# Router logits of the last layer norm in the attention loop recast as column-tiled matmuls with a pick matmul, and the head-pair transposes moved earlier in the trip on TensorE and VectorE

A Trainium2 kernel in raw Bass, reviewed for correctness before it was run.

## The reference

~~~python
import numpy as np
import jax
import jax.numpy as jnp
def _softmax(x, axis=-1):
    return jax.nn.softmax(x, axis=axis)
def _gelu(x):
    return jax.nn.gelu(x, approximate=True)
def _silu(x):
    return jax.nn.silu(x)
def _sigmoid(x):
    return jax.nn.sigmoid(x)
def _layernorm(x, axis=-1, eps=1e-05):
    m = jnp.mean(x, axis=axis, keepdims=True)
    v = jnp.var(x, axis=axis, keepdims=True)
    return (x - m) / jnp.sqrt(v + eps)
def _scatter_add(tgt, idx, src, axis=0):
    return tgt.at[idx].add(src)
def _segment_sum(src, seg, n):
    return jax.ops.segment_sum(src, seg, n)
kernel_name = 'mk_macaron_d1_jaxref_r8_7b8864'
def setup_inputs(seed: int=0):
    np.random.seed(seed)
    _w = jnp.asarray
    def _L0_attn_setup():
        import jax, jax.numpy as jnp
        import numpy as np
        B, S, E, H, G = (2, 256, 256, 16, 4)
        D = E // H
        key = jax.random.key(seed)
        ks = jax.random.split(key, 7)
        scale = 1.0 / np.sqrt(E)
        x = jax.random.normal(ks[0], (B, S, E), dtype=jnp.float32)
        Wq = jax.random.normal(ks[1], (H, E, D), dtype=jnp.float32) * scale
        bq = jax.random.normal(ks[2], (H, D), dtype=jnp.float32) * 0.02
        Wk = jax.random.normal(ks[3], (G, E, D), dtype=jnp.float32) * scale
        bk = jax.random.normal(ks[4], (G, D), dtype=jnp.float32) * 0.02
        Wv = jax.random.normal(ks[5], (G, E, D), dtype=jnp.float32) * scale
        bv = jax.random.normal(ks[6], (G, D), dtype=jnp.float32) * 0.02
        return {'x': x, 'Wq': Wq, 'bq': bq, 'Wk': Wk, 'bk': bk, 'Wv': Wv, 'bv': bv}
    _L0_attn_in = _L0_attn_setup()
    def _L0_ffn_setup():
        import jax, jax.numpy as jnp
        import numpy as np
        H, I, E = (256, 512, 8)
        B, S = (2, 256)
        key = jax.random.key(seed)
        ks = jax.random.split(key, 5)
        scale = 0.02
        return {'hidden_states': jax.random.normal(ks[0], (B, S, H), dtype=jnp.float32), 'router_w': jax.random.normal(ks[1], (H, E), dtype=jnp.float32) * scale, 'gate_w': jax.random.normal(ks[2], (E, H, I), dtype=jnp.float32) * scale, 'up_w': jax.random.normal(ks[3], (E, H, I), dtype=jnp.float32) * scale, 'down_w': jax.random.normal(ks[4], (E, I, H), dtype=jnp.float32) * scale}
    _L0_ffn_in = _L0_ffn_setup()
    _d = {'L0_attn_x': _L0_attn_in['x'], 'L0_attn_Wq': _L0_attn_in['Wq'], 'L0_attn_bq': _L0_attn_in['bq'], 'L0_attn_Wk': _L0_attn_in['Wk'], 'L0_attn_bk': _L0_attn_in['bk'], 'L0_attn_Wv': _L0_attn_in['Wv'], 'L0_attn_bv': _L0_attn_in['bv'], 'L0_ffn_router_w': _L0_ffn_in['router_w'], 'L0_ffn_gate_w': _L0_ffn_in['gate_w'], 'L0_ffn_up_w': _L0_ffn_in['up_w'], 'L0_ffn_down_w': _L0_ffn_in['down_w']}
    _x0 = _d['L0_attn_x']
    _d['L0_attn_x'] = jax.random.normal(jax.random.fold_in(jax.random.key(seed), 1), (8, 256, 256), dtype=_x0.dtype)
    del _x0
    return _d
def reference(L0_attn_x, L0_attn_Wq, L0_attn_bq, L0_attn_Wk, L0_attn_bk, L0_attn_Wv, L0_attn_bv, L0_ffn_router_w, L0_ffn_gate_w, L0_ffn_up_w, L0_ffn_down_w):
    def _L0_attn_ref(x, Wq, bq, Wk, bk, Wv, bv):
        import jax, jax.numpy as jnp
        import numpy as np
        B, S, E, H, G = (2, 256, 256, 16, 4)
        D = E // H
        h, e, d = Wq.shape
        g = Wk.shape[0]
        per = h // g
        s = x.shape[1]
        q = jnp.einsum('bse,hed->bhsd', x, Wq) + bq[None, :, None, :]
        kg = jnp.einsum('bse,ged->bgsd', x, Wk) + bk[None, :, None, :]
        vg = jnp.einsum('bse,ged->bgsd', x, Wv) + bv[None, :, None, :]
        k = jnp.repeat(kg, per, axis=1)
        v = jnp.repeat(vg, per, axis=1)
        scores = jnp.einsum('bhqd,bhkd->bhqk', q, k) * (1.0 / np.sqrt(d))
        causal = jnp.triu(jnp.ones((s, s), dtype=bool), k=1)
        scores = jnp.where(causal[None, None, :, :], -jnp.inf, scores)
        attn = jax.nn.softmax(scores, axis=-1)
        out = jnp.einsum('bhqk,bhkd->bhqd', attn, v)
        return out.transpose(0, 2, 1, 3).reshape(x.shape[0], s, h * d)
    def _L0_ffn_ref(hidden_states, router_w, gate_w, up_w, down_w):
        import jax, jax.numpy as jnp
        import numpy as np
        H, I, E = (256, 512, 8)
        B, S = (2, 256)
        hidden_shape = hidden_states.shape
        x = hidden_states.reshape(-1, hidden_shape[-1])
        route = jax.nn.sigmoid(x @ router_w)
        max_ind = jnp.argmax(route, axis=1)
        max_prob = jnp.take_along_axis(route, max_ind[:, None], axis=1)
        out = jnp.zeros_like(x)
        num_experts = gate_w.shape[0]
        for e in range(num_experts):
            mask = (max_ind == e)[:, None]
            h = jax.nn.silu(x @ gate_w[e]) * (x @ up_w[e])
            out = out + jnp.where(mask, h @ down_w[e], 0.0)
        out = out * max_prob
        return out.reshape(hidden_shape)
    x = L0_attn_x
    x = x + 0.5 * _L0_ffn_ref(_layernorm(x, axis=-1), L0_ffn_router_w, L0_ffn_gate_w, L0_ffn_up_w, L0_ffn_down_w)
    x = x + _L0_attn_ref(_layernorm(x, axis=-1), L0_attn_Wq, L0_attn_bq, L0_attn_Wk, L0_attn_bk, L0_attn_Wv, L0_attn_bv)
    x = x + 0.5 * _L0_ffn_ref(_layernorm(x, axis=-1), L0_ffn_router_w, L0_ffn_gate_w, L0_ffn_up_w, L0_ffn_down_w)
    return x
_drawn_inputs = setup_inputs
def setup_inputs(seed=0):
    import zlib
    import numpy as np
    out = dict(_drawn_inputs(seed))
    spreads = {}
    factors = {'L0_attn_bq': 8.0,
     'L0_attn_bk': 8.0,
     'L0_ffn_router_w': 4.376,
     'L0_ffn_gate_w': 4.08,
     'L0_ffn_up_w': 4.045,
     'L0_ffn_down_w': 4.043}
    for name, (base, spread) in spreads.items():
        noise = np.random.default_rng([zlib.crc32(name.encode()), seed]).standard_normal(out[name].shape)
        drawn = base * np.exp(spread * noise) if base else spread * noise
        out[name] = jnp.asarray(drawn.astype(out[name].dtype))
    for name, factor in factors.items():
        out[name] = (out[name] * factor).astype(out[name].dtype)
    return out
~~~

## The kernel before

This version passed the check below.

Parts that the change does not touch are left out, as marked.

~~~python
from contextlib import ExitStack
import concourse.bass as bass
import numpy as np
from concourse import mybir
F32 = mybir.dt.float32
BF16 = mybir.dt.bfloat16
I32 = mybir.dt.int32
ALU = mybir.AluOpType
ACT = mybir.ActivationFunctionType
AX = mybir.AxisListType
P = 128
B, S, H = 8, 256, 256
T = B * S
NT = T // P
C = H // P
TB = S // P
NE, I = 8, 512
IC = I // P
BA = 5
TA = TB * BA
NO = 14
SUB = 32
NQ = P // SUB
NP = 2 * NE + 1
MIX = 15
NSB = NE + NO
NS = 2 * NE + NO
WE = 3 * C * I
NH, NG, D = 16, 4, 16
HG = NH // NG
PAD = 2 * T
EPS = 1e-5
RSQRT_MAGIC = float(0x5F3759DF)
NEG = -1e30
Q_PART = (0, 0, 0, 2, 1, 1)
K_PART = (2, 1, 0, 0, 0, 1)
KROWS = len(Q_PART) * D
EARLY = 3
WARM = 10
WARM_ARM = 8
WARM_REST = 6
DOUBLE = 5
FIRST_HALF = 2 * NG
AHEAD = NG + 3
SCORES = 3 * NG + 3
WARM_FRONT = 7
WARM_WAIT = 12
WARM_RANKS = 3
WARM_LAST = 9
PHASE_TILES = ((0, TA), (TA, NT))
NV = 11
XG, OB, QB, VB = NE, 4, 3, 4
FIRST_B = (6, 6)
FIRST = 5
STAGE = 8
SLOTS = 4
LOGIT_BANK = (3, 0, 0)
LOGIT_ROUNDS = ((0, 4), (4, 5), (5, 8))
SIDE = (0, 2)
SLOT_STEP = (5, 6)
FINAL = B - 1
NQV = 4
QW = 64
NQB = S // QW
LATE = NH // 4 * B - 7
PAIRS = NG // 2
LATE_PAIR = (LATE + 1) // 2
CONST = {"ident": P, "desc": NE, "lower": NE * NE, "srow": NSB, "base": NE, "end": NE, "over": NE, "prow": 1, "pick": 2 * P // 4}
CONST_AT = dict(zip(CONST, np.cumsum([0] + list(CONST.values())[:-1]).tolist()))
CONST_N = sum(CONST.values())
CONSTB = {"identb": P, "before": P, "ones": P, "iota": P, "toks": NT * 2, "mask": 2 * P}
CONSTB_AT = dict(zip(CONSTB, np.cumsum([0] + list(CONSTB.values())[:-1]).tolist()))
CONSTB_N = sum(CONSTB.values())
# ... lines 74 to 91 left out
def constants():
# ... lines 93 to 118 left out
    put(b, CONSTB_AT, "mask", np.tile(np.where(half[None, :] > half[:, None], NEG, 0.0), (P // QW, 2 * P // QW)))
    return f, b
def macaron(nc, x, wq, bq, wkv, bk, bv, router, wall, constf, constb, onerow,
            out):
    with ExitStack() as ctx:
        def sb(name, shape, dt=F32):
            return ctx.enter_context(nc.sbuf_tensor(name, shape, dt))
        def sem(name):
            return ctx.enter_context(nc.semaphore(name))
        def dram(name, shape, dt=F32):
            return nc.dram_tensor(name, shape, dt).ap()
# ... lines 130 to 132 left out
        W = sb("W", [P, NE * WE])
# ... lines 134 to 176 left out
        J = sb("J", [P, NT, NSB], BF16)
        R1 = sb("R1", [P, NT, P], BF16)
        JV = sb("JV", [P, 2 * 3 * S], BF16)
# ... lines 180 to 224 left out
        V = sb("V", [P, VB, TB, NG, 2 * D])
# ... lines 226 to 231 left out
        OT = sb("OT", [P, 4, S])
# ... lines 233 to 237 left out
        bank = [ctx.enter_context(nc.psum_tensor(f"bank{i}", [P, 512], F32)) for i in range(8)]
        bankm = bank[6][:, 0:P].bitcast(BF16)
        def cst(name):
            return cf[:, CONST_AT[name]:CONST_AT[name] + CONST[name]]
        def cstb(name):
# ... lines 243 to 319 left out
        a_ot = sem("a_ot")
        a_x3 = sem("a_x3")
        s_sw = sem("s_sw")
        s_fin = [sem(f"s_fin{l}") for l in range(2)]
# ... lines 324 to 328 left out
        LN_GROUPS = (((0, BA), (BA, B)), ((0, 1), (1, 2), (2, 5)))
# ... lines 330 to 412 left out
        def round_stats_done(b, seen):
            nc.vector.wait_ge(a_x3, PAIRS * B if b == FINAL else PAIRS * b)
            for t in range(TB * (b - 1), NT if b == FINAL else TB * b):
                mark(nc.vector.bn_stats(bn[:, t, :], xt[:, t, :]), seen)
# ... lines 417 to 421 left out
        def aggregated(b):
            return sum(len(round_tiles(i)) for i in (*range(B - 1), FINAL) if i <= b)
        def round_guess(b, eng, count, seen):
            eng.wait_ge(s_st[2], aggregated(b))
# ... lines 426 to 454 left out
        def ln_transpose(k, b, ps):
# ... lines 456 to 459 left out
            else:
                nc.tensor.wait_ge(a_x3, PAIRS * (b + 1))
            src = xn[:, b % 2] if k == 1 else xt[:, TB * b:TB * b + TB]
            o = ps[:].rearrange("p (c s) -> p c s", c=C)
# ... lines 464 to 468 left out
        def ln_evacuate(k, b, ps):
            nc.scalar.wait_ge(s_xp[k], b + 1)
            dst = xnT[:, b % 2] if k < 2 else xnrT[:]
            nc.scalar.copy(dst, ps[:].rearrange("p (c s) -> p c s", c=C)).then_inc(s_xs[k], 1)
        def centre_pe():
            pe = nc.tensor
# ... lines 475 to 479 left out
        def centre_dve():
            v = nc.vector
            v.wait_ge(s_wc, 1)
            v.tensor_tensor(wrc[:], wr[:], bank[5][:, 0:NE].unsqueeze(1).to_broadcast([P, C, NE]),
                            ALU.subtract).then_inc(s_wc, 1)
            v.wait_ge(s_wc, 2)
            v.wait_ge(s_const, 1)
            v.tensor_copy(wide[:, :, 0, 0:NE], wrc[:]).then_inc(s_wc, 1)
        def spread_router(p):
            p.wait_ge(s_wc, 3)
            for q in range(1, SLOTS):
                p.tensor_copy(wide[:, :, q, NE * q:NE * q + NE], wrc[:]).then_inc(s_wc, 1)
        def round_of(b):
            return next(i for i, (b0, b1) in enumerate(LOGIT_ROUNDS) if b0 <= b < b1)
        def logits_first(b):
            pe = nc.tensor
            i = round_of(b)
            b0, b1 = LOGIT_ROUNDS[i]
            pe.wait_ge(s_xs[0], b + 1)
            if b == 0:
                pe.wait_ge(s_wc, 3)
            elif i == 0:
                pe.wait_ge(s_wc, 3 + b)
            if b == b0 and i == 2:
                pe.wait_ge(s_lc, i)
            for c in range(C):
                for t in range(TB):
                    j = TB * c + t
                    last = pe.matmul(bank[LOGIT_BANK[i]][32 * j:32 * j + 32, 0:P], wide[:, c, b - b0, :],
                                     xnT[:, b % 2, c, t * P:(t + 1) * P], start=(b == b0), stop=(b == b1 - 1),
                                     tile_position=(0, 32 * j))
            last.then_inc(s_lt, 1)
        def logits_turn(i):
            a = nc.scalar
            a.wait_ge(s_lt, LOGIT_ROUNDS[i][1])
            if i == 2:
                a.wait_ge(s_lp[0], 1)
            a.copy(turned[:, i % 2, 0:P], bank[LOGIT_BANK[i]][:, 0:P]).then_inc(s_lc, 1)
        def logits_pick(i):
            pe = nc.tensor
            b0, b1 = LOGIT_ROUNDS[i]
            pe.wait_ge(s_lc, i + 1)
            n = TB * NE
            pe.matmul(bank[4 if i < 2 else 3][:, n * b0:n * b1], turned[:, i % 2, 0:P], cst("pick")[:, 0:n * (b1 - b0)],
                      start=True, stop=True).then_inc(s_lp[0], 1)
        def logits(b, ps):
            pe = nc.tensor
            pe.wait_ge(s_xs[2], b + 1)
            for i in range(TB):
                for c in range(C):
                    last = pe.matmul(ps[:, i * NE:(i + 1) * NE], xnrT[:, c, i * P:(i + 1) * P],
                                     wrc[:, c, :], start=(c == 0), stop=(c == C - 1))
            last.then_inc(s_lp[1], 1)
        def logits_copy(b, ps):
            a = nc.scalar
            a.wait_ge(s_lp[1], b + 1)
            a.copy(lg[:, TB * b:TB * b + TB], ps[:, 0:TB * NE].rearrange("p (t e) -> p t e", e=NE)).then_inc(s_ls, 1)
        def route_scale(l, phase):
            v = nc.vector
            t0, t1 = PHASE_TILES[phase]
            if l == 0:
                v.wait_ge(s_lp[0], 2 + phase)
                v.wait_ge(s_rs[0], phase + 1)
                raw = bank[(4, 3)[phase]][:, t0 * NE:t1 * NE].rearrange("p (t e) -> p t e", e=NE)
            else:
                v.wait_ge(s_ls, t1 // TB)
                v.wait_ge(s_rs[2], (t1 // TB + 1, FINAL + 1)[phase])
                raw = lg[:, t0:t1]
            v.tensor_tensor(sg[:, t0:t1], raw, rsf[:, t0:t1].unsqueeze(2).to_broadcast([P, t1 - t0, NE]),
                            ALU.mult).then_inc(s_sg[l], 1)
        def route_exp(l, phase):
            a = nc.scalar
            t0, t1 = PHASE_TILES[phase]
            a.wait_ge(s_sg[l], phase + 1)
            a.activation(sg[:, t0:t1], sg[:, t0:t1], ACT.Exp, scale=-1.0).then_inc(s_ex[l], 1)
        def rows_written(eng, phase):
            if phase == 0:
                eng.wait_ge(s_rowa, 16 * BA)
            else:
                eng.wait_ge(s_rowb, 16 * (B - BA))
        def write_rows(eng, b):
            eng.wait_ge(a_x3, PAIRS * (b + 1))
            eng.dma_start(rows[S * b:S * b + S, :].rearrange("(t p) f -> p t f", p=P),
                          xt[:, TB * b:TB * b + TB, :]).then_inc(s_rowa if b < BA else s_rowb, 16)
        def route_choice(l, phase, seen, parts=(0, 1, 2)):
            v = nc.vector
            t0, t1 = PHASE_TILES[phase]
            n = t1 - t0
            sgt, eqt, pmt, payt, prt, valst = (a[:, t0:t1] for a in (sg, eq, pm, pay, pr, vals))
            mxt = payt[:, :, 0]
            desc = cst("desc").unsqueeze(1).to_broadcast([P, n, NE])
            if 0 in parts:
                mark(v.tensor_copy(payt[:, :, 1], mv[:, t0:t1, 0]), seen)
# ... lines 573 to 607 left out
        def slots(l, phase, seen, ps):
# ... lines 609 to 615 left out
            v.tensor_scalar(gidx[:, j0:j0 + n], tf[:, 0:n], float((TA * P, T)[phase] - 1), None,
                            ALU.min).then_inc(done, 1)
            v.tensor_copy(sidx[:, j0:j0 + n], tf[:, 0:n]).then_inc(done, 1)
            msj = ms[:, :, j0:j0 + n]
# ... lines 620 to 624 left out
        def rest_places(l, seen, ranks):
# ... lines 626 to 629 left out
            mark(v.tensor_tensor(rk[:, TA:NT], ranks[:, TA * NE:P].rearrange("p (t e) -> p t e", e=NE),
                                 na[:, 0, :].unsqueeze(1).to_broadcast([P, NT - TA, NE]), ALU.add), seen)
            link(v.tensor_scalar(bt[:, 3, :], na[:, 0, :], float(P), None, ALU.min), seen)
            link(v.tensor_tensor(rem[:, 0, :], na[:, 1, :], bt[:, 3, :], ALU.subtract), seen)
            mark(v.tensor_tensor(bt[:, 2, :], cst("base"), bt[:, 3, :], ALU.subtract), seen)
            lower = cst("lower").rearrange("p (e f) -> p e f", e=NE)
            link(v.tensor_scalar(no[:], rem[:, 0, :], float(P), float(SUB - 1 - P), ALU.max, ALU.add), seen)
            link(v.tensor_scalar(no[:], no[:], SUB.bit_length() - 1, None, ALU.arith_shift_right), seen)
            link(v.tensor_tensor(lw[:], no[:].unsqueeze(1).to_broadcast([P, NE, NE]), lower, ALU.mult), seen)
            link(v.tensor_reduce(bt[:, 0, :], lw[:], AX.X, ALU.add), seen)
            link(v.tensor_tensor(bt[:, 1, :], bt[:, 0, :], no[:], ALU.add), seen)
            mark(v.scalar_tensor_tensor(out=bt[:, 3, :], in0=bt[:, 0, :], scalar=float(SUB), in1=cst("over"),
                                        op0=ALU.mult, op1=ALU.add), seen)
            mark(v.tensor_scalar(bt[:, 4, :], bt[:, 0, :], float(NQ), None, ALU.min), seen)
            link(v.tensor_scalar(bt[:, 5, :], bt[:, 1, :], float(NQ), None, ALU.min), seen)
            link(v.tensor_tensor(bt[:, 5, :], bt[:, 5, :], bt[:, 4, :], ALU.subtract), seen)
            link(v.scalar_tensor_tensor(out=rem[:, 1, :], in0=bt[:, 5, :], scalar=-float(SUB), in1=rem[:, 0, :],
                                        op0=ALU.mult, op1=ALU.add), seen)
            link(v.tensor_scalar(tl[:], rem[:, 1, :], float(P), -1.0, ALU.max, ALU.add), seen)
            link(v.tensor_scalar(tl[:], tl[:], P.bit_length() - 1, None, ALU.arith_shift_right), seen)
            mark(v.scalar_tensor_tensor(out=bt[:, 6, :], in0=bt[:, 5, :], scalar=float(SUB), in1=cst("end"),
                                        op0=ALU.mult, op1=ALU.add), seen)
            mark(v.tensor_tensor(bt[:, 7, :], bt[:, 5, :], bt[:, 0, :], ALU.add), seen)
# ... lines 653 to 658 left out
        def rest_positions(l, seen):
# ... lines 660 to 662 left out
            link(v.tensor_tensor(rk[:], rk[:], by_expert(bt[:, 2, :]), ALU.add), seen)
            link(v.tensor_tensor(rg[:], rk[:], by_expert(cst("end")), ALU.is_ge), seen)
            mark(v.tensor_tensor(sg[:], rk[:], by_expert(bt[:, 6, :]), ALU.is_ge), seen)
            link(v.tensor_tensor(rg[:], rg[:], by_expert(bt[:, 3, :]), ALU.mult), seen)
# ... lines 667 to 678 left out
        def rest_onehots(l):
            v = nc.vector
            v.tensor_tensor(J[:], jt[:].unsqueeze(2).to_broadcast([P, NT, NSB]),
                            cst("srow")[:, 0:NSB].unsqueeze(1).to_broadcast([P, NT, NSB]),
                            ALU.is_equal).then_inc(s_jj[l], 1)
            h = NT // 2
# ... lines 685 to 696 left out
        def rest_experts(l, seen):
            v = nc.vector
            link(v.tensor_tensor(eq4[:], bt[:, 1, :].unsqueeze(1).to_broadcast([P, NQ, NE]),
                                 cst("srow")[:, 0:NQ].unsqueeze(2).to_broadcast([P, NQ, NE]), ALU.is_le), seen)
            link(v.tensor_reduce(ef4[:, 0, :], eq4[:], AX.X, ALU.add), seen)
            link(v.tensor_scalar(ef4[:, 1, :], ef4[:, 0, :], float(NE - 1), float(P), ALU.min, ALU.mult), seen)
            v.tensor_scalar(widx[:], ef4[:, 1, :], cst("prow"), None, ALU.add).then_inc(s_us[l], 1)
            n = NO - 1
            link(v.tensor_tensor(eg[:], bt[0:1, 4, :].unsqueeze(1).to_broadcast([1, n, NE]),
                                 cst("srow")[0:1, 0:n].unsqueeze(2).to_broadcast([1, n, NE]), ALU.is_le), seen)
            link(v.tensor_reduce(ef[:, 0, :], eg[:], AX.X, ALU.add), seen)
            link(v.tensor_scalar(ef[:, 1, :], ef[:, 0, :], float(NE - 1), float(WE), ALU.min, ALU.mult), seen)
            v.tensor_copy(eoff[:, 0:n], ef[:, 1, :]).then_inc(s_us[l], 1)
            v.tensor_copy(eoff[:, n:n + 1], bt[0:1, 4, NE - 1:NE]).then_inc(s_us[l], 1)
        def warm(n=WARM, ps=bank[3]):
            for i in range(n):
                nc.tensor.matmul(ps[:], identb, cb[:, 0:4 * P], start=True, stop=True)
        def first_ranks_pe(l, ranks, counts):
            pe = nc.tensor
# ... lines 716 to 718 left out
            o2 = oh[:].rearrange("p t e -> p (t e)")[:, 0:n]
            pe.matmul(ranks[:, 0:n], cstb("before"), o2, start=True, stop=False)
            for s in range(1, TA):
                last = pe.matmul(ranks[:, s * NE:n], cstb("ones"), o2[:, 0:n - s * NE],
# ... lines 723 to 738 left out
        def rest_ranks_pe(l, ranks):
# ... lines 740 to 742 left out
            o2 = oh[:].rearrange("p t e -> p (t e)")[:, TA * NE:]
            pe.matmul(ranks[:, TA * NE:P], cstb("before"), o2, start=True, stop=False)
            for s in range(1, NT - TA):
                pe.matmul(ranks[:, TA * NE + s * NE:P], cstb("ones"), o2[:, 0:n - s * NE],
# ... lines 747 to 988 left out
        def ffn_act(l):
            a = nc.scalar
            def copy_tile(n):
                a.wait_ge(f_xp[l], n + 1)
                if n >= 2:
                    a.wait_ge(f_up[l], n - 1)
                a.copy(xT[:, n % 2], bank[5][:, 0:H].rearrange("p (c s) -> p c s", c=C)).then_inc(f_xs[l], 1)
            def copy_hidden(n):
                a.wait_ge(f_hp[l], mixed_before(n) + 1)
                a.wait_ge(f_y[l], n - 1)
                a.copy(hT[:, n % 2], bank[4][:].rearrange("p (i s) -> p i s", i=IC)).then_inc(f_hs[l], 1)
            def gate(n):
                a.wait_ge(f_gp[l], n + 1)
# ... lines 1002 to 1121 left out
        def a_proj_q(b, ps=(bank[7], bank[7]), halves=(0, 1)):
            pe = nc.tensor
            if 0 in halves:
                pe.wait_ge(s_xs[1], b + 1)
            for m in halves:
                for c in range(C):
# ... lines 1128 to 1135 left out
        def a_vt_act(b, ps=bank[6]):
            a = nc.scalar
            a.wait_ge(a_kv, b + 1)
            if b >= 1:
                a.wait_ge(a_vp, b)
            a.copy(vT[NG * D:P], ps[NG * D:P, 0:S]).then_inc(a_vt, 1)
        def a_vt_pe(b, ps=bank[6]):
            nc.tensor.wait_ge(a_vt, b + 1)
# ... lines 1144 to 1148 left out
        def a_split_act(b, ps=(bank[7], bank[7])):
# ... lines 1150 to 1152 left out
            for m in range(2):
                a.wait_ge(a_q, 2 * b + (m + 1 if ps[0] is not ps[1] else 2))
                last = a.activation(q32[:, :, m, :], ps[m][:, m * S:(m + 1) * S].rearrange("p (i q) -> p i q", i=NQB),
                                    ACT.Identity, bias=bq_s[:, m:m + 1])
            last.then_inc(a_q32, 1)
        def a_split_act2(b):
            a_high_q(b)
            a_high_k(b)
        def a_high_q(b):
            a = nc.scalar
            if b >= 2:
                a.wait_ge(a_qs[(b - 2) % QB], stacks_written(b - 2))
            a.wait_ge(a_q32, b + 1)
            a.copy(qp[:, b % 2, 0], q32[:]).then_inc(a_qh, 1)
        def a_high_k(b):
            a = nc.scalar
            a.wait_ge(a_k32, b + 1)
            a.copy(kp[:, b % 2, 0], k32[:]).then_inc(a_qh, 1)
        def a_split_act3(b):
            a = nc.scalar
            a.wait_ge(a_qr, 2 * b + 1)
            a.copy(qp[:, b % 2, 1], qr[:]).then_inc(a_qm, 1)
            a.wait_ge(a_qr, 2 * b + 2)
            a.copy(kp[:, b % 2, 1], kr[:]).then_inc(a_qm, 1)
        def a_split_dve(b, ps=bank[6]):
            a_split_k(b, ps)
# ... lines 1179 to 1239 left out
        def stacks_written(b):
            n = 16 * (len(Q_PART) + len(K_PART))
            return n * (b // QB) + (16 * len(Q_PART) if b % QB == 0 else n)
        def a_max_row(sp, b):
            r = b % QB
            sp.wait_ge(a_ms, b + 1)
            sp.dma_start(Qs[KROWS:KROWS + 1, r].rearrange("o h i n -> o (h i n)"), mT[:]).then_inc(a_mq[r], 16)
        def a_max_pe(n):
# ... lines 1248 to 1251 left out
            if n == 0:
                pe.wait_ge(s_plain, 16 * (1 + K_PART.count(1)))
                pe.wait_ge(a_qa, 16 * (len(Q_PART) + len(K_PART) - K_PART.count(1)))
            elif n == FIRST_HALF or b > 0 and g == 0 and u == 0:
                pe.wait_ge(a_qs[r], stacks_written(b))
# ... lines 1257 to 1266 left out
            pe.matmul(o[:].rearrange("p (h k) -> p h k", h=2)[:, :, diagonal], identb,
                      cstb("mask")[:, 0:2 * w].rearrange("p (h k) -> p h k", h=2),
                      start=False, stop=True).then_inc(a_a, 1)
        def a_max_dve(n):
            v = nc.vector
# ... lines 1272 to 1295 left out
        def a_scores(n, u):
# ... lines 1297 to 1304 left out
            for h in range(2):
                o = bank[u][:, h * S:(h + 1) * S].rearrange("p (m i q) -> p i m q", m=2, i=2)
                last = pe.matmul(o, Ks[0:KROWS + 1, r, g, k0:k0 + P],
                                 Qs[0:KROWS + 1, r, 2 * g + h, i0:i0 + 2].rearrange("p i (m q) -> p i m q", m=2),
                                 start=True, stop=True)
            last.then_inc(a_st, 1)
        def a_exp(n, u):
# ... lines 1312 to 1324 left out
        def a_values(n):
# ... lines 1326 to 1333 left out
            for h in range(HG):
                pe.matmul(bank[5][32 * h:32 * h + 32, c0:c0 + S].rearrange("p (u q) -> p u q", u=2),
                          V[:, b % VB, 0, g, :], early[:, h], start=True, stop=False, tile_position=(0, 32 * h))
            for h in range(HG):
                last = pe.matmul(bank[5][32 * h:32 * h + 32, c0 + P:c0 + S], V[:, b % VB, 1, g, :],
                                 PT[:, n % 2, 1024 + h * P:1024 + (h + 1) * P], start=False, stop=True,
                                 tile_position=(0, 32 * h))
            last.then_inc(a_o, 1)
        def a_values_copy(n):
            a = nc.scalar
            a.wait_ge(a_o, n + 1)
            if n >= 4:
                a.wait_ge(a_ot, n // 2 - 1)
            a.copy(OT[:, n % 4, :], bank[5][:, (n % 2) * S:(n % 2) * S + S]).then_inc(a_os, 1)
        def heads_bank(k):
            return bank[3] if k >= LATE_PAIR and k % 2 else bank[7]
        def a_heads_pe(k):
            pe = nc.tensor
            pe.wait_ge(a_os, 2 * k + 2)
            if k > LATE_PAIR:
                pe.wait_ge(a_x3, k - 1)
            elif k == LATE_PAIR:
                pe.wait_ge(a_am, 3 * NG * B)
                pe.wait_ge(a_x3, k - 1)
            elif k >= 1:
                pe.wait_ge(a_x3, k)
            for i in range(TB):
                for m in range(2):
# ... lines 1362 to 1364 left out
        def heads(k):
            return heads_bank(k)[:].rearrange("p (t h d) -> p t h d", t=TB, h=2 * HG)
        def a_heads_sum(k, seen):
            nc.vector.wait_ge(a_ot, k + 1)
            mark(nc.vector.reciprocal(rc[:], heads(k)[:, :, :, D]), seen)
# ... lines 1370 to 1373 left out
        def a_heads_add(k, seen):
# ... lines 1375 to 1377 left out
            xs = xt[:, TB * b:TB * b + TB, w * m:w * (m + 1)]
            nc.vector.tensor_tensor(xs, xs, at[:], ALU.add).then_inc(a_x3, 1)
        def owners(n):
            v = nc.vector
# ... lines 1382 to 1400 left out
        def attention_pe():
# ... lines 1402 to 1416 left out
            a_proj_kv(1, PRO_KV[1])
            ln_transpose(1, 2, PRO_T[2])
            warm(2, bank[0])
            pe.wait_ge(s_one, 16)
            for n in range(3 * AHEAD):
                a_max_pe(n)
                if n == 0:
                    a_vt_pe(1, PRO_KV[1])
                if n == 2:
                    pe.wait_ge(a_q32, 1)
                    a_proj_q(2, PRO_Q[2], (0,))
                if n == 4:
                    a_proj_q(2, PRO_Q[2], (1,))
                if n == 6:
                    pe.wait_ge(a_v, 1)
                    pe.wait_ge(a_k32, 1)
                    a_proj_kv(2, PRO_KV[2])
                if 3 * NG - 2 <= n < SCORES:
                    warm(2, bank[0])
                if n == 3 * NG - 1:
                    a_neg_pe(0)
                if n == 3 * NG + 1:
                    a_vt_pe(2, PRO_KV[2])
                    pe.wait_ge(a_q32, 3)
                    ln_transpose(1, 3, PRO_T[3])
                if n == SCORES:
                    warm(3, bank[0])
                    pe.wait_ge(a_v, 3)
                    for i in range(3):
                        a_scores(0, i)
            for n in range(NG * B):
                b, g = divmod(n, NG)
                if n + 1 < NG * B:
                    a_scores(n + 1, 0)
                for c in chunks(n, 0):
                    a_max_pe(c)
                if n + 1 < NG * B:
                    a_scores(n + 1, 1)
                if g == 1 and b + 3 < B:
                    a_vt_pe(b + 3)
                if g == 2 and b >= 1:
                    pe.wait_ge(a_ms, min(b + 2, B))
                    if b >= 2:
                        pe.wait_ge(s_ls, b - 1)
                    ln_transpose(2, b - 1, bank[6])
                if g == 3 and b >= 1:
                    logits(b - 1, bank[6])
                for c in chunks(n, 1):
                    a_max_pe(c)
                if n + 1 < NG * B:
                    a_scores(n + 1, 2)
                if g == 1:
                    if b >= 2:
                        pe.wait_ge(s_ls, b - 1)
                    pe.wait_ge(a_v, min(b + 4, B))
                    if b + 1 < B:
                        a_neg_pe(b + 1)
                a_values(n)
                for c in chunks(n, 2):
                    a_max_pe(c)
                if g == 0 and b + 3 < B:
                    if n >= 2:
                        pe.wait_ge(a_x3, n // 2 - 1)
                    a_proj_q(b + 3)
                    a_proj_kv(b + 3)
                if g == 0 and b == B - 3:
                    pe.wait_ge(s_ls, b - 1)
                    warm(5, bank[6])
                if n == LATE + 2:
                    warm(WARM_RANKS, bank[4])
                    first_ranks_pe(1, bank[4], bank[4][:, P:])
                if n == LATE + 4:
                    first_slots_pe(1, bank[4][:, P:])
                if n >= 2 and n % 2 == 0:
                    pe.wait_ge(a_q32, min(b + 4, B))
                    a_heads_pe(n // 2 - 1)
                if g == 3 and b + 4 < B:
                    pe.wait_ge(a_ms, b + 2)
                    if b >= 1:
                        pe.wait_ge(s_ls, b)
                    ln_transpose(1, b + 4, bank[6])
            a_heads_pe(PAIRS * B - 1)
            pe.wait_ge(s_ls, B - 1)
            warm(WARM_LAST, bank[2])
            ffn_pe(1)
        PRO_T = (bank[6], bank[0], bank[6], bank[7])
        PRO_Q = ((bank[7], bank[4]), (bank[1], bank[1]), (bank[7], bank[7]))
        PRO_KV = (bank[5], bank[2], bank[5])
        @block.sync
        def _(sp):
            for b in range(B):
                sp.dma_start(xt[:, TB * b:TB * b + TB, :],
                             x[S * b:S * b + S, :].rearrange("(t p) f -> p t f", p=P)).then_inc(s_x[b], 16)
            def load_expert(e):
                n = WE // 3
                for m in range(3):
                    sp.dma_start(W[:, e * WE + m * n:e * WE + (m + 1) * n],
                                 wall[e * P:(e + 1) * P, m * n:(m + 1) * n]).then_inc(s_w[e], 16)
            for e in range(EARLY):
                load_expert(e)
            for e in range(EARLY, NE):
                sp.wait_ge(s_pace, e - EARLY + 1)
                load_expert(e)
            for dst, src in ((wq_s[:], wq.rearrange("(c p) e -> p c e", p=P)),
                             (wkv_s[:], wkv.rearrange("(c p) e -> p c e", p=P)),
                             (bq_s[:], bq), (bk_s[:], bk), (bv_s[:], bv)):
                sp.dma_start(dst, src).then_inc(s_aw, 16)
            sp.wait_ge(s_most, 1)
            sp.wait_ge(f_up[0], MIX + 1)
            for b in range(B):
                if b == 1:
                    sp.wait_ge(s_fin[0], 1)
# ... lines 1529 to 1591 left out
        def _(a):
# ... lines 1593 to 1595 left out
            for b in range(B):
                if b >= 2:
                    a.wait_ge(s_lt, b - 1)
                ln_evacuate(0, b, bank[6 + b % 2])
                if b == BA - 1:
# ... lines 1601 to 1606 left out
            ln_evacuate(1, 0, PRO_T[0])
            a_split_act(0, PRO_Q[0])
            a_high_q(0)
            a_vt_act(0, PRO_KV[0])
            a_high_k(0)
            a_split_act3(0)
            a_stack_k(a, 0, 0)
            ln_evacuate(1, 1, PRO_T[1])
            a_split_act(1, PRO_Q[1])
            a_vt_act(1, PRO_KV[1])
            ln_evacuate(1, 2, PRO_T[2])
            a_high_q(1)
            a_high_k(1)
            a_split_act3(1)
            a_stack_k(a, 1, 0)
            a_split_act(2, PRO_Q[2])
            a_keys_act(2, PRO_KV[2])
            a_high_q(2)
            a_high_k(2)
            a_vt_act(2, PRO_KV[2])
            a_split_act3(2)
            ln_evacuate(1, 3, PRO_T[3])
            for u in range(3):
                a_exp(0, u)
            for n in range(NG * B):
                b, g = divmod(n, NG)
                more = n + 1 < NG * B
                prep = b + 3 < B
                if more:
                    a_exp(n + 1, 0)
                if prep and g == 1:
                    a_split_act2(b + 3)
                if prep and g == 2:
                    a_split_act3(b + 3)
                if more:
                    a_exp(n + 1, 1)
                    a_exp(n + 1, 2)
                if g == 2 and b >= 1:
                    ln_evacuate(2, b - 1, bank[6])
                    write_rows(a, b - 1)
                a_values_copy(n)
                if prep and g == 0:
                    a_split_act(b + 3)
                    a_vt_act(b + 3)
                if g == 3 and b >= 1:
                    logits_copy(b - 1, bank[6])
                if n == LATE:
                    route_exp(1, 0)
                if g == 3 and b + 4 < B:
                    ln_evacuate(1, b + 4, bank[6])
            write_rows(a, B - 1)
            ffn_act(1)
        @block.vector
        def _(v):
            seen = [0]
            v.memset(R1[:, 0:4, :], 0.0).then_inc(s_zero, 1)
            v.memset(avg, 1.0 / H).then_inc(s_zero, 1)
            for t in range(*tiles(0, 0)):
                ln_sums(0, t, seen)
                if t == 1:
                    centre_dve()
            ln_stats(0, 0, seen)
            ln_newton(0, 0, seen, v)
            route_scale(0, 0)
            t0, t1 = tiles(0, 1)
            ln_sums(0, t0, seen)
            v.wait_ge(s_cb, 16)
            route_choice(0, 0, seen)
            first_values(0, seen)
            first_ranks(0, seen, bank[5])
            ln_sums(0, t0 + 1, seen)
            slots(0, 0, seen, bank[1])
            for t in range(t0 + 2, t1):
                ln_sums(0, t, seen)
            ln_stats(0, 1, seen)
            normalise(0, 0)
            ln_newton(0, 1, seen, v)
            normalise(0, 1)
            route_scale(0, 1)
            route_choice(0, 1, seen)
            ffn_dve(0, seen)
            rest_dve(seen)
            for t in range(*tiles(1, 0)):
                ln_sums(1, t, seen)
            ln_stats(1, 0, seen)
            ln_newton(1, 0, seen, v)
            ln_apply(0)
            for t in range(*tiles(1, 1)):
                ln_sums(1, t, seen)
            ln_stats(1, 1, seen)
            t0, t1 = tiles(1, 2)
            for t in range(t0, t1 - TB):
                ln_sums(1, t, seen)
            a_split_k(0, PRO_KV[0])
            a_rest_q(0)
            a_rest_k(0)
            a_split_dve3(0)
            ln_apply(1)
            for t in range(t1 - TB, t1):
                ln_sums(1, t, seen)
            ln_stats(1, 2, seen)
            v.wait_ge(s_const, 3)
            a_split_v(0, PRO_KV[0])
            ln_newton(1, 2, seen, v)
            ln_apply(2)
            a_split_k(1, PRO_KV[1])
            for n in range(3 * AHEAD):
                a_max_dve(n)
                if n == 3 * NG - 1:
                    a_neg_dve(0)
                    a_neg_copy(0)
                    a_split_v(1, PRO_KV[1])
                    ln_apply(3)
                if n == 3 * NG:
                    a_split_v(2, PRO_KV[2])
            for n in range(NG * B):
                b, g = divmod(n, NG)
                prep = b + 3 < B
                if g == 1 and prep:
                    a_split_k(b + 3)
                pair = n >= 3 and n % 2 == 1
                if pair:
                    a_heads_sum(n // 2 - 1, seen)
                for c in chunks(n, 0):
                    a_max_dve(c)
                if pair:
                    a_heads_div(n // 2 - 1, seen)
                if g == 2 and 1 <= b < B - 2:
                    round_stats_done(b, seen)
                if g == 1 and prep:
                    a_split_v(b + 3)
                if pair:
                    a_heads_add(n // 2 - 1, seen)
                for c in chunks(n, 1):
                    a_max_dve(c)
                if g == 2 and b < B - 2:
                    round_aggr(b, seen)
                if g == 1 and prep:
                    a_split_dve2(b + 3)
                if g == 1 and b + 1 < B:
                    a_neg_copy(b + 1)
                for c in chunks(n, 2):
                    a_max_dve(c)
                if g == 0 and b + 1 < B:
                    a_neg_dve(b + 1)
                if g == 0 and b + 5 < B:
                    round_stats_next(b, seen)
                if n == LATE:
                    route_scale(1, 0)
                    round_stats(B - 2, seen)
                if n == LATE + 1:
                    route_choice(1, 0, seen, (0, 1))
                if n == LATE + 2:
                    route_choice(1, 0, seen, (2,))
                    first_values(1, seen)
                if n == LATE + 3:
                    first_ranks(1, seen, bank[4])
                if n == LATE + 5:
                    slots(1, 0, seen, bank[4][:, P:])
            a_heads_sum(PAIRS * B - 1, seen)
            a_heads_div(PAIRS * B - 1, seen)
            a_heads_add(PAIRS * B - 1, seen)
            ffn_dve(1, seen)
        @block.tensor
        def _(pe):
            pe.wait_ge(s_zero, 1)
            for i in range(WARM_FRONT):
                pe.matmul(bank[3][:], R1[:, 0, :], R1[:, 0:4, :].rearrange("p t r -> p (t r)"), start=True, stop=True)
            pe.wait_ge(s_cf, 16)
            for b in range(B):
                if b >= 2:
                    pe.wait_ge(s_xs[0], b - 1)
                ln_transpose(0, b, bank[6 + b % 2])
                if b == 0:
# ... lines 1781 to 1798 left out
def kernel(**inputs):
# ... lines 1800 to 1821 left out
    args = [nc.dram_tensor(n, v.shape, mybir.dt.from_np(v.dtype), kind="ExternalInput").ap()
            for n, v in arrays.items()]
    out = nc.dram_tensor("out", (T, H), F32, kind="ExternalOutput").ap()
# ... lines 1825 to 1828 left out
~~~

## The change

The second FFN's router logits previously used 128-column stationary loads of the tokens for only eight output columns. They are now formed with the small router weight as the stationary operand, in four 32-column tiles of the array. ScalarE copies the result out and one matmul with the existing `pick` constant sums the two halves and turns them back to token-major. The head-pair transposes and their division and residual add move from the end of one trip and the following odd trip into the early part of the even trip, so the residual is ready sooner and TensorE waits less.

~~~diff
--- before.py
+++ after.py
@@ -529,8 +529,26 @@
                 for c in range(C):
                     last = pe.matmul(ps[:, i * NE:(i + 1) * NE], xnrT[:, c, i * P:(i + 1) * P],
                                      wrc[:, c, :], start=(c == 0), stop=(c == C - 1))
             last.then_inc(s_lp[1], 1)
+        def logits_tiles(b, ps):
+            pe = nc.tensor
+            pe.wait_ge(s_xs[2], b + 1)
+            for c in range(C):
+                for t in range(TB):
+                    j = TB * c + t
+                    last = pe.matmul(ps[32 * j:32 * j + NE, 0:P], wrc[:, c, :], xnrT[:, c, t * P:(t + 1) * P],
+                                     start=True, stop=True, tile_position=(0, 32 * j))
+            last.then_inc(s_lt, 1)
+        def logits_tiles_copy(b, ps):
+            a = nc.scalar
+            a.wait_ge(s_lt, B + b + 1)
+            a.copy(xnrT[:, 0, 0:P], ps[:, 0:P]).then_inc(s_lc, 1)
+        def logits_tiles_pick(b, ps):
+            pe = nc.tensor
+            pe.wait_ge(s_lc, len(LOGIT_ROUNDS) + b + 1)
+            pe.matmul(ps[:, S:S + TB * NE], xnrT[:, 0, 0:P], cst("pick")[:, 0:TB * NE],
+                      start=True, stop=True).then_inc(s_lp[1], 1)
         def logits_copy(b, ps):
             a = nc.scalar
             a.wait_ge(s_lp[1], b + 1)
             a.copy(lg[:, TB * b:TB * b + TB], ps[:, 0:TB * NE].rearrange("p (t e) -> p t e", e=NE)).then_inc(s_ls, 1)
@@ -1449,8 +1467,11 @@
                 if n + 1 < NG * B:
                     a_scores(n + 1, 0)
                 for c in chunks(n, 0):
                     a_max_pe(c)
+                if n >= 2 and n % 2 == 0:
+                    pe.wait_ge(a_q32, min(b + (3, 4)[g > 0], B))
+                    a_heads_pe(n // 2 - 1)
                 if n + 1 < NG * B:
                     a_scores(n + 1, 1)
                 if g == 1 and b + 3 < B:
                     a_vt_pe(b + 3)
@@ -1459,9 +1480,9 @@
                     if b >= 2:
                         pe.wait_ge(s_ls, b - 1)
                     ln_transpose(2, b - 1, bank[6])
                 if g == 3 and b >= 1:
-                    logits(b - 1, bank[6])
+                    logits_tiles(b - 1, bank[6])
                 for c in chunks(n, 1):
                     a_max_pe(c)
                 if n + 1 < NG * B:
                     a_scores(n + 1, 2)
@@ -1471,13 +1492,15 @@
                     pe.wait_ge(a_v, min(b + 4, B))
                     if b + 1 < B:
                         a_neg_pe(b + 1)
                 a_values(n)
+                if g == 3 and b >= 1:
+                    logits_tiles_pick(b - 1, bank[6])
                 for c in chunks(n, 2):
                     a_max_pe(c)
                 if g == 0 and b + 3 < B:
                     if n >= 2:
-                        pe.wait_ge(a_x3, n // 2 - 1)
+                        pe.wait_ge(a_x3, n // 2)
                     a_proj_q(b + 3)
                     a_proj_kv(b + 3)
                 if g == 0 and b == B - 3:
                     pe.wait_ge(s_ls, b - 1)
@@ -1486,11 +1509,8 @@
                     warm(WARM_RANKS, bank[4])
                     first_ranks_pe(1, bank[4], bank[4][:, P:])
                 if n == LATE + 4:
                     first_slots_pe(1, bank[4][:, P:])
-                if n >= 2 and n % 2 == 0:
-                    pe.wait_ge(a_q32, min(b + 4, B))
-                    a_heads_pe(n // 2 - 1)
                 if g == 3 and b + 4 < B:
                     pe.wait_ge(a_ms, b + 2)
                     if b >= 1:
                         pe.wait_ge(s_ls, b)
@@ -1639,8 +1659,11 @@
                 if prep and g == 2:
                     a_split_act3(b + 3)
                 if more:
                     a_exp(n + 1, 1)
+                if g == 3 and b >= 1:
+                    logits_tiles_copy(b - 1, bank[6])
+                if more:
                     a_exp(n + 1, 2)
                 if g == 2 and b >= 1:
                     ln_evacuate(2, b - 1, bank[6])
                     write_rows(a, b - 1)
@@ -1648,9 +1671,9 @@
                 if prep and g == 0:
                     a_split_act(b + 3)
                     a_vt_act(b + 3)
                 if g == 3 and b >= 1:
-                    logits_copy(b - 1, bank[6])
+                    logits_copy(b - 1, bank[6][:, S:])
                 if n == LATE:
                     route_exp(1, 0)
                 if g == 3 and b + 4 < B:
                     ln_evacuate(1, b + 4, bank[6])
@@ -1723,14 +1746,13 @@
                 b, g = divmod(n, NG)
                 prep = b + 3 < B
                 if g == 1 and prep:
                     a_split_k(b + 3)
-                pair = n >= 3 and n % 2 == 1
-                if pair:
-                    a_heads_sum(n // 2 - 1, seen)
+                pair = n >= 2 and n % 2 == 0
                 for c in chunks(n, 0):
                     a_max_dve(c)
                 if pair:
+                    a_heads_sum(n // 2 - 1, seen)
                     a_heads_div(n // 2 - 1, seen)
                 if g == 2 and 1 <= b < B - 2:
                     round_stats_done(b, seen)
                 if g == 1 and prep:
~~~

## The check

The check is the build for the chip, then a run in the instruction-level simulator with its race detector on. The run must end, and the outputs must be finite and agree with the reference within bounds. The ways it can end:

A. it passes
B. a data race: two accesses to the same memory (SBUF, PSUM or DRAM) that nothing orders, a PSUM bank conflict among them
C. a semaphore race: a wait that different increments can meet, or an increment or clear that is not ordered with a wait and can change what the wait sees
D. deadlock or hang: instructions wait on each other for ever, whether the build finds the cycle, the simulator stops, or the run times out
E. NaN or inf turns up in an output or on the way
F. wrong values: finite, but they differ from the reference by more than the check allows
G. a read of memory that was never written or still holds another tile's data, or an access out of bounds
H. the build refuses the kernel: no space, an operand or instruction that the hardware rules do not allow, or a check of the builder such as low-precision accumulation
I. the chip stops the program with an error

## The review, before the run

**Bank 7, the riskiest move.** At n = 4b, `a_heads_pe(2b-1)` now runs before `a_proj_q(b+3)`.
- The heads overwrite the projection of round b+2, so `a_q32 >= b+3` is the right count. Three come from the prologue and one per round from trip 4b.
- At g == 2 the last projection is round b+3, and `(3, 4)[g > 0]` gives b+4.
- `a_proj_q` must then wait until VectorE has consumed pair 2b-1. That is `a_x3 >= n // 2` = 2b, the new value.
- VectorE adds pair 2b-1 in trip 4b itself, after `chunks(n, 0)`. TensorE issued that pair after the same chunks, so no cycle forms.

**Pair numbering.** VectorE now takes even n from 2 to 30, k = 0..14, and pair 15 after the loop. TensorE does the same.
- `a_heads_pe(k)` waits `a_os >= n`, which is ScalarE's copy in trip n-1.
- `a_values_copy(n)` waits `a_ot >= n//2-1`, which is reached earlier than before.

**Bank 3.** Pair 13 at n = 28 waits `a_am >= 96`, now ahead of that trip's chunks 1 and 2. It would hang if score maxima remained there. The prologue does 21 of 96, seven groups ahead. `LATE` = 25 = 32-7, and bank 4 is handed to the ranks at n = 27, so the chunks end by n = 24. The body of `chunks` is not shown, so this is inferred.

**VectorE order.** `a_heads_sum`, `a_heads_div` and `a_heads_add` already ran back to back after the loop, so their own waits suffice. `round_stats_done(b)` now falls between division and add at n = 4b+2. It needs `a_x3 >= 2b`, which trip 4b reached. It reads tiles of round b-1 while the add writes round b.

**Late routing.** TensorE's ranks at trip 27 need only VectorE's trip 26. The slots at 29 need VectorE's trip 28, which needs only TensorE's trip 28. No cycle was found.

**Semaphores of the new logits.**
- `s_lt` is 8 after `logits_first`; round b waits `B + b + 1`, so 9 to 15.
- `s_lc` is 3 after the three turns; the pick waits `3 + b + 1`.
- `s_lp[1]` still rises once per round, so `logits_copy` is unchanged, as is the last round's path through `logits`.
- ScalarE copies after `a_exp(n+1, 1)`. TensorE has issued those scores and the tile matmuls by then, and it waits for the copy only after `a_values(n)`. This also holds at n = 31, where no scores follow.

**Bank 6.**
- The tile matmuls wait `s_xs[2]`, so the transpose has been evacuated.
- Between tiles and pick, TensorE issues maxima, scores and values; the shown scores use banks 0–2 and the values bank 5.
- The pick writes columns 256:272, and `logits_copy(b - 1, bank[6][:, S:])` reads exactly those.
- Later users wait `s_ls`: b at `ln_transpose(1, b+4)`, and 4 at the warm-up of b = 5.

**Rows never written by the tiles.** Each tile writes 8 of 32 partitions, and ScalarE copies all 128. The other 24 hold the transpose of `xt`, which `ln_transpose(2, ...)` wrote over the full bank, so they are finite. `start=True` clears bits, not data, as the Trainium skill's "PSUM — Partial Sum Buffer" states. The old `logits` already read data after a later start in the same bank.

**Pick layout.** `logits_first` places slot q at row 32j+8q+e, with j = 2c+t. Columns 0:16 therefore select q = 0 for both c and give 8t+e. Stale rows meet zeros. `lg` keeps its (t, e) layout.

**`xnrT` reuse.** ScalarE overwrites `xnrT[:, 0, 0:P]` only after `s_lt` shows that the tile reads ended. The next evacuation follows `logits_copy` on ScalarE, which waited for the pick.

**Operands.** An 8-column stationary at column positions 0/32/64/96 fits a 32-column tile, and the output starts match. `wrc` and `xnrT` were already paired in one matmul. fp32 for `xnrT` beside `pick` is inferred.

**Least trust:** the wait for all maxima at pair 13, because `chunks` is hidden; after that, the 8-column tiles in the builder.

Chances: A 86%, B 4%, C 1%, D 4%, E 1%, F 2%, G 1%, H 1%, I 0%.

Forecast: A.

## The result

The version passed the check. It also gave the right result on a Trainium2 chip.

## Which parts matter

Each of these was run through the same check:

- the change without its part at lines 1453 to 1463 (from `if n + 1 < NG * B:`) of the kernel before: deadlocked ("DeadlockException: Deadlock detected! / simulate(): machine quiescent with 53 timeline(s) still parked — deadlock: /   core 0 I-182: parked on SemWait { wait: SyncWait { sync_type: semaphore, id: 238, ant_name: Some("a_ms"), wait_mode: sem_ge_imm, wait_value: Some(3), wait_reg: None }, receive_overhead_ns: 0 }")
- the change without its part at lines 1475 to 1479 (from `for c in chunks(n, 2):`) of the kernel before: failed with a data race ("PsumBankConflict: PSUM bank conflict (core 0): PE WRITE(bank7) and the earlier DVE READ(bank7) both use PSUM bank 7, partitions 0-31, and nothing orders them: the earlier instruction is DVE instruction #344 and engine PE is only synchronized with DVE instructions through #342. Two engines may not access one 2048-byte PSUM bank within the same 32-partition quadrant at the same time, reads included and whether or not their bytes overlap (here partitions 0-127 on DVE and 0-127 on PE): the bank is one single-ported RAM per partition and the hardware does not")

## Why

**The raised wait for bank 7.** In trip n = 4b with 1 ≤ b ≤ 4, TensorE now issues `a_heads_pe(n // 2 - 1)`, which is pair 2b-1, and later `a_proj_q(b + 3)`. Both write bank 7. In between, VectorE reads the pair in `a_heads_sum` and `a_heads_div`, and `a_heads_add` raises `a_x3` to 2b.

The ordering line is `pe.wait_ge(a_x3, n // 2)`, which is 2b. In trip 4 it asks for 2, so pair 1 has been consumed. The old value asks for 1, which pair 0 already met in trip 2.

The second run with a part left out decides this. It stopped with "PE WRITE(bank7) and the earlier DVE READ(bank7) both use PSUM bank 7 ... and nothing orders them". By its line range that run also lacks `logits_tiles_pick`. The pick writes bank 6, so the conflict belongs to the wait.

The new wait closes no cycle. VectorE adds pair 2b-1 after `chunks(n, 0)`, and TensorE issued those maxima and the pair before it reaches the wait.

**The moved transposes must be there.** The late `a_heads_pe` is gone from the loop, so the early one is the only source of pairs 0 to 14. In code order VectorE comes to `a_heads_sum(0)` in trip 2, and to `a_neg_dve(2)` and `a_neg_copy(2)` only in trips 4 and 5.

Without the early call, VectorE waits in trip 2 on `a_ot` for a transpose never issued. The run without that part deadlocked, with one waiter parked on `a_ms` at 3. That fits, if `a_neg_copy` raises `a_ms` once per round; its body is left out.

That run also kept the old `logits` call, so `s_lt` would have missed its ninth count. ScalarE first needs that in trip 7, after trip 5, so the absent transposes stop the program first.

**The count of `a_q32`.** At g = 0 with 1 ≤ b ≤ 4 the last projection issued into bank 7 is that of round b+2. Pair 2b-2 already overwrote it in trip 4b-2, after waiting for a count of b+3, and `(3, 4)[g > 0]` asks for that same count again. The old b+4 would ask for a projection that TensorE issues later in the same trip, so TensorE would wait on itself (not run).

**Pair 13.** At n = 28 it waits for `a_am` at 96, now before that trip's later chunks. A maximum left in those chunks would have hung TensorE. The pass shows that none was.

**The new logits.**
- `s_lt` stands at 8 after the first layer, and the copies wait for 9 to 15.
- `s_lc` stands at 3, and the picks wait for 4 to 10.
- `s_lp[1]` still rises once per round.
- ScalarE overwrites `xnrT[:, 0, 0:P]` only after the tile matmuls that read it have raised `s_lt`.
- The pick writes columns 256 to 271 of bank 6, and `logits_copy(b - 1, bank[6][:, S:])` reads the same ones. Without that offset, ScalarE would copy tile results laid out by expert as logits by token (not run).

**Unwritten rows.** Each tile writes 8 of 32 partitions, and ScalarE copies all 128. The other rows hold finite values from `ln_transpose`, which covered the bank. By the slot layout of `logits_first` they meet zero rows of `pick`. The lines that fill `pick` are left out, so this rests on the layout and on the right values.

**Not settled.** Each run takes out two edits together. No run isolates the logits path, the `a_q32` count or the VectorE move.

## On a chip

Little is left open here, since the version also gave the right result on a Trainium2 chip. A simulator pass alone would leave open how the silicon handles four column tiles in bank 6 and the rows they leave unwritten; the Trainium skill's "PSUM — Partial Sum Buffer" supports both, stating that different column tiles may access one bank on disjoint partitions at the same time and that a first matmul clears status bits, not data.

## The review in hindsight

The forecast of A was right. The deciding step was the one on bank 7: "`a_proj_q` must then wait until VectorE has consumed pair 2b-1. That is `a_x3 >= n // 2` = 2b, the new value." It named the two writers, the reader between them and the count. The run without the raised wait failed on that bank with those engines.

The same section placed the VectorE add against the TensorE wait in code order before it ruled out a cycle. It also gave the lower `a_q32` count at g = 0, though its reason was loose: pair 2b-2, not pair 2b-1, overwrites the projection of round b+2, behind the same count.

The least trust went to the wait for all maxima at pair 13, which depends on lines left out. The review marked its answer there as inferred, and the pass bears out that no maxima remained in the later chunks; it does not show that they end by n = 24. The logits counts, the column offset and the stale rows were closed by numbers and agree with the right values. Apart from that reason, no flaw stands out.

## What to carry to other kernels

When a producer into a shared PSUM bank moves earlier in a loop trip, recompute the wait of every later writer of that bank. A count that was enough in the old order can already be met before the new reader has run, and the result is a bank conflict, as the run with the old wait showed. Check also that the raised count is reached by work issued before the wait in code order, and that a producer moved on one engine still exists for each consumer on the other, because a missing one deadlocks.
